# A change to a kernel

A Trainium2 kernel in raw Bass. Each change is traced through the code before it is run; then its result is given, and at the end why.

## The inputs

From the reference program:

~~~python
kernel_name = 'mk_flamingo_gated_d2_seqx_r8_a7bb2d'
~~~

The reference program's inputs, by name, type and shape:

~~~text
x: float32 [64, 64, 256]
ctx_2048: float32 [64, 64, 256]
g_xattn: float32 [2]
g_ffn: float32 [2]
L0_xattn_q_w: float32 [256, 2048]
L0_xattn_q_b: float32 [2048]
L0_xattn_k_w: float32 [256, 2048]
L0_xattn_k_b: float32 [2048]
L0_xattn_v_w: float32 [256, 2048]
L0_xattn_v_b: float32 [2048]
L0_xattn_ki_w: float32 [256, 2048]
L0_xattn_ki_b: float32 [2048]
L0_xattn_vi_w: float32 [256, 2048]
L0_xattn_vi_b: float32 [2048]
L0_xattn_o_w: float32 [2048, 256]
L0_xattn_o_b: float32 [256]
L0_xattn_nq_s: float32 [2048]
L0_xattn_nkt_s: float32 [2048]
L0_xattn_nki_s: float32 [2048]
L0_ffn_W: float32 [256, 256]
L0_ffn_b: float32 [256]
L0_ffn_lora_A: float32 [8, 16, 256]
L0_ffn_lora_B: float32 [8, 256, 16]
L0_ffn_gate_w: float32 [8, 256]
L0_ffn_gate_b: float32 [8]
L1_ffn_A: float32 [8, 64, 256]
L1_ffn_Bw: float32 [8, 256, 64]
L1_ffn_Wg: float32 [8, 256]
~~~

## The kernel

This version passes the check below. Parts that the changes do not touch are left out, as marked.

~~~python
from contextlib import ExitStack
import concourse.bass as bass
from concourse import mybir
F32 = mybir.dt.float32
F32R = mybir.dt.float32r
I32 = mybir.dt.int32
ALU = mybir.AluOpType
ACT = mybir.ActivationFunctionType
AXX = mybir.AxisListType.X
P = 128
BATCH, SEQ, D = 64, 64, 256
H, HD = 16, 128
INNER = H * HD
DC = D // P
NT = 4
GT = NT * P
NG = BATCH * SEQ // GT
E0, R0 = 8, 16
E1, R1 = 8, 64
K0 = 2
LN_EPS, RMS_EPS = 1e-5, 1e-6
LORA_SCALING, EXPERT_SCALING = 16.0 / 16.0, 64.0 / 16.0
RSQRT_SEED = 0x5F3759DF
BIG = 1e30
class Signal:
    def __init__(self, sem, per):
        self.sem, self.per = sem, per
    def wait(self, eng, g, i):
        value = g * self.per + (i + 1)
        if isinstance(g, int) and value <= 0:
            return
        eng.wait_ge(self.sem, value)
class Chain:
    def __init__(self, eng, sem):
        self.eng, self.sem, self.base, self.n = eng, sem, 0, 0
    def start(self, base):
        self.base, self.n = base, 0
    def mark(self, ins):
        self.n += 1
        ins.then_inc(self.sem, 1)
    def wait(self):
        self.eng.wait_ge(self.sem, self.base + self.n)
    def link(self, ins):
        self.mark(ins)
        self.wait()
def rsqrt(dve, chain, y, t, v):
    chain.link(dve.tensor_scalar(t.bitcast(I32), v.bitcast(I32), 1, None, ALU.logical_shift_right))
    chain.link(dve.tensor_scalar(y.bitcast(I32), t.bitcast(I32), -1.0, float(RSQRT_SEED), ALU.mult, ALU.add))
    for _ in range(3):
        chain.link(dve.tensor_tensor(t, y, y, ALU.mult))
        chain.link(dve.scalar_tensor_tensor(out=t, in0=t, scalar=-0.5, in1=v, op0=ALU.mult, op1=ALU.mult))
        chain.link(dve.scalar_tensor_tensor(out=y, in0=t, scalar=1.5, in1=y, op0=ALU.add, op1=ALU.mult))
# ... lines 53 to 58 left out
    chain.link(dve.scalar_tensor_tensor(out=t, in0=t, scalar=0.25 * D, in1=var_eps, op0=ALU.mult, op1=ALU.add))
# ... lines 60 to 66 left out
def first_attention(nc, x, ctx, g_xattn, q_w, q_b, ki_w, ki_b, vi_w, vi_b, o_w, o_b, nq_s, nki_s, x1_dram):
    CHAIN_PER = 100
    PREP_USES = 2 + 2 * 10
    PREP_BANKS = 6
    RAW_SLOTS = 3
# ... lines 72 to 76 left out
    with ExitStack() as stack:
        def sb(name, shape, dt=F32):
            return stack.enter_context(nc.sbuf_tensor(name, shape, dt))
        def sem(name):
            return stack.enter_context(nc.semaphore(name))
        def signal(name, per):
            return Signal(sem(name), per)
# ... lines 84 to 95 left out
        tg = sb("tg", [P, 2])
        obias = sb("obias", [P, D])
        xin = sb("xin", [P, NT, D])
        cin = sb("cin", [P, NT, D])
        stats = sb("stats", [P, NT, 6])
        mean = sb("mean", [P, NT])
        var_eps = sb("var_eps", [P, NT])
        rstd = sb("rstd", [P, NT])
# ... lines 104 to 135 left out
        banks = [stack.enter_context(nc.psum_tensor(f"bank{i}", [P, 512], F32)) for i in range(8)]
# ... lines 137 to 142 left out
        s_tanh = sem("s_tanh")
# ... lines 144 to 151 left out
        cin_in = signal("cin_in", 16)
# ... lines 153 to 219 left out
            def group(g, last):
                at = g if isinstance(g, int) else bass.ds(g, 1)
                def view(t):
                    return t[at] if isinstance(g, int) else t[at].rearrange("g p t d -> p (g t) d")
                if not last:
                    load_inputs(g + 1)
                x1_out.wait(sp, g - 1, 15)
                if isinstance(g, int) and g == 0:
                    sp.wait_ge(s_prepev, PREP_USES)
                    sp.wait_ge(s_wlo, 8)
                sp.dma_start(xres[:, :, :], view(x_t)).then_inc(xres_in.sem, 16)
                x1_ready.wait(sp, g, 0)
                sp.dma_start(view(x1_dram), xres[:, :, :]).then_inc(x1_out.sem, 16)
# ... lines 233 to 247 left out
            def group(g):
                xres_in.wait(pool, g, 15)
                pool.tensor_tensor(xres[:, :, :], xres[:, :, :],
                                   obias[:, :].unsqueeze(1).to_broadcast([P, NT, D]),
                                   ALU.add).then_inc(xres_ready.sem, 1)
# ... lines 253 to 329 left out
            def three(out, lhs, rhs, start, stop, **kw):
                pairs = [(0, 0), (0, 1), (1, 0)]
                for n, (a, b) in enumerate(pairs):
                    last = pe.matmul(out, lhs[a], rhs[b], start=start and n == 0, stop=stop and n == 2, **kw)
                return last
# ... lines 335 to 497 left out
        def _(dve):
# ... lines 499 to 530 left out
            def normalise(g):
                for t in range(NT):
                    last = dve.tensor_scalar(xin[:, t, :], xin[:, t, :], mean[:, t:t + 1], rstd[:, t:t + 1],
                                             ALU.subtract, ALU.mult)
                last.then_inc(xn_ready.sem, 1)
# ... lines 536 to 566 left out
            def prob_copy(g, h):
                pt_full.wait(dve, g, h)
                for q in range(2):
                    for b in range(2):
                        src = at_ps[q * SEQ:(q + 1) * SEQ, 0:2 * P].rearrange("p (t s) -> p t s", t=2)
# ... lines 572 to 596 left out
            def residual(g):
                o_full.wait(dve, g, H - 1)
                xres_ready.wait(dve, g, 0)
                for i in range(2):
                    rows = xres[:, 2 * i:2 * i + 2, :].rearrange("p t d -> p (t d)")
                    last = dve.scalar_tensor_tensor(out=rows, in0=o_ps[i][:, :], scalar=tg[:, 0:1], in1=rows,
                                                    op0=ALU.mult, op1=ALU.add)
                last.then_inc(x1_ready.sem, 1)
# ... lines 605 to 652 left out
            dve.wait_ge(s_tanh, 1)
            dve.tensor_scalar(obias[:, :], obias[:, :], tg[:, 0:1], None, ALU.mult).then_inc(s_obias, 1)
# ... lines 655 to 665 left out
            with dve.Fori(1, NG - 1) as g:
# ... lines 667 to 669 left out
                assert chain.n == CHAIN_PER, chain.n
            chain.start(done + (NG - 2) * CHAIN_PER)
            for h in range(H + ATT_LAG):
# ... lines 673 to 679 stand in the diff
    CT1 = C1 // P
    B_NT = 2 * NT
    with ExitStack() as stack:
        def sb(name, shape, dt=F32):
            return stack.enter_context(nc.sbuf_tensor(name, shape, dt))
        def sem(name):
            return stack.enter_context(nc.semaphore(name))
        def signal(name, per):
            return Signal(sem(name), per)
        def both(name, shape):
            return sb(name + "_hi", shape, F32R), sb(name + "_lo", shape, F32R)
        w0t = both("w0t", [P, DC, D])
# ... lines 692 to 698 stand in the diff
        raw_g = sb("raw_g", [E0, 2, D])
        raw_b0 = sb("raw_b0", [P, 2, E0, R0])
        raw_a1 = sb("raw_a1", [P, CT1, D])
        raw_b1 = sb("raw_b1", [P, 2, E1, R1])
        ident = sb("ident2", [P, P])
        tg = sb("tg2", [P, 4])
        tgh = sb("tgh", [P, 1])
# ... lines 706 to 718 stand in the diff
        work = sb("work", [P, NT, E0])
        pick = [sb(f"pick{i}", [P, NT, E0]) for i in range(2)]
        top = sb("top", [P, 2, NT])
        best = sb("best", [P, NT])
        gexp = sb("gexp", [P, NT])
        gw = sb("gw", [P, 2, NT])
        gates = sb("gates", [P, NT, E0])
        xg = sb("xg", [P, NT, C0])
        xgt = both("xgt", [P, GT])
        x2 = sb("x2", [P, NT, D])
        xn2 = sb("xn2", [P, NT, D])
# ... lines 730 to 744 stand in the diff
        s_raw = sem("s_rawin")
        s_gate = sem("s_gate2")
        s_tanh = sem("s_tanh2")
        s_scaled = sem("s_scaled")
        s_prep = sem("s_prep2")
        s_prep_hi = sem("s_prep_hi")
        s_prep_lo = sem("s_prep_lo")
        s_chain = sem("s_chain2")
        x1_in = signal("x1_in2", 16)
# ... lines 754 to 759 stand in the diff
        xt1_hi_ready = signal("xt1_hi_ready", 2)
        xt1_ready = signal("xt1_ready", 2)
        xa_ready = signal("xa_ready", 2)
# ... lines 763 to 774 stand in the diff
        xt3_ready = signal("xt3_ready", 2)
        lg1_ready = signal("lg1_ready", 1)
        lg1_read = signal("lg1_read", 1)
        ex1_ready = signal("ex1_ready", 1)
        hm_ready = signal("hm_ready", NT)
# ... lines 780 to 809 stand in the diff
            sp.dma_start(raw_g[:, 0, :], gate_w).then_inc(s_raw, 16)
# ... lines 811 to 823 stand in the diff
            pool.dma_start(tg[:, 0:2], g_xattn.partition_broadcast(P)).then_inc(s_gate, 16)
            pool.dma_start(tg[:, 2:4], g_ffn.partition_broadcast(P)).then_inc(s_gate, 16)
            pool.dma_start(bias0[:, :], b0.partition_broadcast(P)).then_inc(s_gate, 16)
            pool.dma_start(gbias[:, :], gate_b.partition_broadcast(P)).then_inc(s_gate, 16)
            identity(pool, s_ident, ident[:, :])
# ... lines 829 to 841 stand in the diff
                 [(0, DC * D, [t[:, :, :].rearrange("p c d -> p (c d)") for t in w0t])]),
                ([(raw_a0[:, c * P:(c + 1) * P], P, c * C0) for c in range(DC)]
# ... lines 844 to 850 stand in the diff
                   [(0, C1, [t[:, c, :] for t in a1t])]) for c in range(DC)],
                *[([(raw_b1[:, o, 2 * k:2 * k + 2, :].rearrange("p e r -> p (e r)"), P, (k - k0) * D + o * P)
# ... lines 853 to 857 left out
        def _(act):
            for o in range(2):
                act.dma_start(raw_b0[:, o, :, :], lora_b[:, o * P:(o + 1) * P, :].rearrange("e p r -> p e r")).then_inc(s_raw, 16)
                act.dma_start(raw_b1[:, o, :, :], b1[:, o * P:(o + 1) * P, :].rearrange("e p r -> p e r")).then_inc(s_raw, 16)
# ... lines 862 to 918 stand in the diff
                pairs = [(0, 0), (0, 1), (1, 0)]
                for n, (a, b) in enumerate(pairs):
                    last = pe.matmul(out, lhs[a], rhs[b], start=start and n == 0, stop=stop and n == 2, **kw)
                return last
# ... lines 923 to 928 left out
            pe.wait_ge(s_prep_lo, len(prep_uses()))
            def take(i, parts, before, name, j):
                u = PLACE[name, j]
                for back in range(len(banks), 2 * len(USES), len(banks)):
# ... lines 933 to 939 stand in the diff
                def bank(j):
                    return take(i, parts, before, name, j)
                def turned(j, src):
                    b = bank(j)
                    for t in range(2):
                        for c in range(DC):
                            last = pe.transpose(b[:, (t * DC + c) * P:(t * DC + c + 1) * P],
                                                src[:, 2 * j + t, c * P:(c + 1) * P], ident[:, :])
                    last.then_inc(full[name].sem, 1)
                if name == "xt1":
                    xn1_ready.wait(pe, g, 0)
                    for j in range(2):
                        turned(j, xn1)
                elif name == "ct":
                    cin_in.wait(pe, g, 15)
                    for j in range(2):
                        turned(j, cin)
                elif name == "xt3":
                    xn3_ready.wait(pe, g, 0)
                    for j in range(2):
                        turned(j, xn3)
                elif name == "aff":
                    xn2_ready.wait(pe, g, 0)
                    for j in range(B_NT):
                        b, t, rows = bank(j), j // 2, slice(j % 2 * SEQ, (j % 2 + 1) * SEQ)
# ... lines 965 to 978 left out
                elif name == "att":
                    for j in range(2):
                        ct_ready.wait(pe, g, j)
                        th_ready.wait(pe, g, 4 * j + 3)
# ... lines 983 to 990 left out
                        last.then_inc(full[name].sem, 1)
                elif name == "xg":
                    xg_ready.wait(pe, g, 0)
# ... lines 994 to 996 left out
                    last.then_inc(full[name].sem, 1)
                elif name == "lora":
                    xgt_ready.wait(pe, g, 0)
                    for j in range(2):
                        b = bank(j)
                        for t in range(2):
                            s = slice((2 * j + t) * P, (2 * j + t + 1) * P)
                            dst = b[:, t * D:(t + 1) * D]
                            for c in range(DC):
                                three(dst, [h[:, c, s] for h in xt1], [h[:, c, :] for h in w0t],
                                      start=c == 0, stop=False)
                            last = three(dst, [h[:, s] for h in xgt], [h[:, :] for h in b0t], start=False, stop=True)
                        last.then_inc(full[name].sem, 1)
# ... lines 1010 to 1023 stand in the diff
                            last = three(b[:, :], [h[:, c, s] for h in xt3], [h[:, c, :] for h in a1t],
                                         start=c == 0, stop=c == DC - 1)
                        last.then_inc(full[name].sem, 1)
                elif name == "hm":
                    for t in range(NT):
                        hm_ready.wait(pe, g, t)
# ... lines 1030 to 1032 left out
                        last.then_inc(full[name].sem, 1)
                elif name == "y":
                    for j in range(2):
                        b = bank(j)
                        for t in range(2):
                            hmt_ready.wait(pe, g, 2 * j + t)
                            for k in range(CT1):
                                last = three(b[:, t * D:(t + 1) * D], [h[:, 2 * j + t, k, :] for h in hmt],
                                             [h[:, k, :] for h in b1t], start=k == 0, stop=k == CT1 - 1)
                        last.then_inc(full[name].sem, 1)
# ... lines 1043 to 1203 stand in the diff
        "L1_ffn_A", "L1_ffn_Bw", "L1_ffn_Wg"]
def build(nc, a, out):
    x1 = nc.dram_tensor("x1_scratch", (NG, P, NT, D), F32, kind="Internal").ap()
# ... lines 1207 to 1226 left out
~~~

## The check

Each version is built for the chip and then run in the instruction-level simulator with its race detector on. The run must end, and the outputs must be finite and agree with the reference within bounds. A version can fail by a data race, a semaphore race, a deadlock, NaN or inf, wrong values, a read of memory that it has not written, or a refusal by the build. The simulator fills memory that was never written with NaN and refuses most reads of bytes that still belong to an earlier tile.

## Change 1, to the kernel above

~~~diff
--- before.py
+++ after.py
@@ -673,7 +673,8 @@
                 step(NG - 1, h, False, True)
             residual(NG - 1)
 def remaining_layers(nc, x1_dram, ctx, g_xattn, g_ffn, w0, b0, lora_a, lora_b, gate_w, gate_b, a1, b1, wg1, out):
-    CHAIN_PER = 97
+    CHAIN_PER = 92
+    LAG = {"A": 0, "B": 1, "C": 2}
     c_t = ctx.rearrange("b s d -> (b s) d").rearrange("(g t p) d -> g p t d", g=NG, p=P)
     out_t = out.rearrange("b s d -> (b s) d").rearrange("(g t p) d -> g p t d", g=NG, p=P)
     C0, C1 = E0 * R0, E1 * R1
@@ -692,7 +693,7 @@
         a0t = both("a0t", [P, DC, C0 + E0])
         b0t = both("b0t", [P, D])
         a1t = both("a1t", [P, DC, C1])
-        g1t = both("g1t", [P, DC, E1])
+        g1t = sb("g1t", [P, DC, E1])
         b1t = both("b1t", [P, CT1, D])
         raw_w0 = sb("raw_w0", [P, DC, D])
         raw_a0 = sb("raw_a0", [P, D])
@@ -706,13 +707,16 @@
         bias0 = sb("bias0", [P, D])
         gbias = sb("gbias", [P, E0])
         prefer = sb("prefer", [P, NT, E0])
-        x1 = sb("x1", [P, NT, D])
-        xn1 = sb("xn1", [P, NT, D])
         stats = sb("stats2", [P, NT, 6])
         mean = sb("mean2", [P, NT])
         var_eps = sb("var_eps2", [P, NT])
-        rstd = sb("rstd2", [P, NT])
         ntmp = sb("ntmp2", [P, NT])
+        rstd = [sb(f"rstd2_{n}", [P, NT]) for n in range(3)]
+        shift = [sb(f"shift{n}", [P, NT]) for n in range(3)]
+        x1 = sb("x1", [P, NT, D])
+        x1b = sb("x1b", [P, NT, D])
+        xn1 = sb("xn1", [P, NT, D])
+        xt1_f = sb("xt1_f", [P, DC, GT])
         xt1 = both("xt1", [P, DC, GT])
         xa = sb("xa", [P, NT, C0])
         lg0 = sb("lg0", [P, NT, E0])
@@ -730,15 +734,19 @@
         cin = sb("cin2", [P, NT, D])
         ct = sb("ct", [P, DC, GT])
         csum = sb("csum", [P, NT])
+        x2c = sb("x2c", [P, NT, D])
         th = sb("th", [P, B_NT, DC, D])
         x3 = sb("x3", [P, NT, D])
         xn3 = sb("xn3", [P, NT, D])
+        xt3_f = sb("xt3_f", [P, DC, GT])
         xt3 = both("xt3", [P, DC, GT])
         lg1 = sb("lg1", [P, NT, E1])
         ex1 = sb("ex1", [P, NT, E1])
         coef = sb("coef", [P, NT, E1])
         hm = sb("hm", [P, NT, C1])
+        hmt_f = sb("hmt_f", [P, NT, CT1, P])
         hmt = both("hmt", [P, NT, CT1, P])
+        result = sb("result", [P, NT, D])
         banks = [stack.enter_context(nc.psum_tensor(f"ban2k{i}", [P, 512], F32)) for i in range(8)]
         s_ident = sem("s_ident2")
         s_const = sem("s_const")
@@ -754,6 +762,7 @@
         cin_in = signal("cin_in2", 16)
         out_sent = signal("out_sent", 16)
         x1b_ready = signal("x1b_ready", 1)
+        scales = [signal(f"scales{n}", 1) for n in range(3)]
         xn1_ready = signal("xn1_ready", 1)
         xn2_ready = signal("xn2_ready", 1)
         xn3_ready = signal("xn3_ready", 1)
@@ -763,12 +772,13 @@
         lg0_ready = signal("lg0_ready", 2)
         gap_ready = signal("gap_ready", 1)
         gexp_ready = signal("gexp_ready", 1)
-        gates_ready = signal("gates_ready", 1)
         xg_ready = signal("xg_ready", 1)
         xgt_hi_ready = signal("xgt_hi_ready", 1)
         xgt_ready = signal("xgt_ready", 1)
         x2_ready = signal("x2_ready", 2)
         ct_ready = signal("ct_ready", 2)
+        csum_ready = signal("csum_ready", 1)
+        x2c_ready = signal("x2c_ready", 1)
         th_ready = signal("th_ready", B_NT)
         x3_ready = signal("x3_ready", 2)
         xt3_hi_ready = signal("xt3_hi_ready", 2)
@@ -780,30 +790,36 @@
         hmt_hi_ready = signal("hmt_hi_ready", NT)
         hmt_ready = signal("hmt_ready", NT)
         y_ready = signal("y_ready", 2)
-        RING = [("xt1", 2, "A", xt1_ready), ("ct", 2, "B", ct_ready), ("aff", B_NT, "B", th_ready),
-                ("xa", 2, "A", lg0_ready), ("att", 2, "B", x3_ready), ("xg", 1, "A", xgt_ready),
-                ("xt3", 2, "B", xt3_ready), ("lora", 2, "A", x2_ready), ("lg", 1, "B", lg1_read),
-                ("h", NT, "B", hm_ready), ("hm", NT, "B", hmt_ready), ("y", 2, "B", y_ready)]
+        RING = [("xt1", 2, "A", xt1_hi_ready), ("ct", 2, "B", ct_ready), ("aff", B_NT, "B", th_ready),
+                ("xa", 2, "A", lg0_ready), ("xt3", 2, "C", xt3_hi_ready), ("lg", 1, "C", lg1_read),
+                ("h", NT, "C", hm_ready), ("xg", 1, "A", xgt_ready), ("hm", NT, "C", hmt_hi_ready),
+                ("lora", 2, "A", x2_ready), ("y", 2, "C", y_ready), ("att", 2, "B", x3_ready)]
         full = {name: signal(f"{name}_full", n) for name, n, _, _ in RING}
         USES = [(name, i, part, read) for name, n, part, read in RING for i in range(n)]
         PLACE = {(name, i): u for u, (name, i, _, _) in enumerate(USES)}
         assert len(USES) % len(banks) == 0
         def bank_of(name, i):
             return banks[PLACE[name, i] % len(banks)]
+        def token_major(bank):
+            return bank[:, :].rearrange("p (t c n) -> p t c n", t=2, c=DC)
+        def feature_major(buf, i):
+            return buf[:, :, 2 * i * P:2 * (i + 1) * P].rearrange("p c (t n) -> p t c n", t=2)
         block = stack.enter_context(nc.Block())
         @block.sync
         def _(sp):
             def at(t, g):
                 return t[g] if isinstance(g, int) else t[bass.ds(g, 1)].rearrange("g p t d -> p (g t) d")
             def load_x1(g):
-                x2_ready.wait(sp, g - 1, 1)
+                xn1_ready.wait(sp, g - 1, 0)
+                x1b_ready.wait(sp, g - 1, 0)
                 sp.dma_start(x1[:, :, :], at(x1_dram, g)).then_inc(x1_in.sem, 16)
             def load_ctx(g):
-                x3_ready.wait(sp, g - 1, 1)
+                th_ready.wait(sp, g - 1, B_NT - 1)
+                csum_ready.wait(sp, g - 1, 0)
                 sp.dma_start(cin[:, :, :], at(c_t, g)).then_inc(cin_in.sem, 16)
             def store(g):
                 y_ready.wait(sp, g, 1)
-                sp.dma_start(at(out_t, g), x3[:, :, :]).then_inc(out_sent.sem, 16)
+                sp.dma_start(at(out_t, g), result[:, :, :]).then_inc(out_sent.sem, 16)
             load_x1(0)
             sp.dma_start(raw_w0[:, :, :], w0.rearrange("(c p) d -> p c d", p=P)).then_inc(s_raw, 16)
             sp.dma_start(raw_a0[:, :], lora_a.rearrange("e r d -> (e r) d")).then_inc(s_raw, 16)
@@ -811,13 +827,15 @@
             sp.dma_start(raw_g[:, 1, :], wg1).then_inc(s_raw, 16)
             load_ctx(0)
             load_x1(1)
-            with sp.Fori(1, NG - 1) as i:
+            load_x1(2)
+            load_ctx(1)
+            with sp.Fori(2, NG - 1) as i:
+                load_x1(i + 1)
                 load_ctx(i)
-                load_x1(i + 1)
-                store(i - 1)
+                store(i - 2)
             load_ctx(NG - 1)
-            store(NG - 2)
-            store(NG - 1)
+            for g in range(NG - 3, NG):
+                store(g)
             out_sent.wait(sp, NG - 1, 15)
         @block.gpsimd
         def _(pool):
@@ -829,13 +847,42 @@
             for e in range(E0):
                 pool.memset(prefer[:, :, e:e + 1], float(E0 - e)).then_inc(s_const, 1)
             pool.wait_ge(s_scaled, 1)
-            def group(g):
-                xn1_ready.wait(pool, g, 0)
-                pool.tensor_tensor(x1[:, :, :], x1[:, :, :], bias0[:, :].unsqueeze(1).to_broadcast([P, NT, D]),
+            def biased(g):
+                x1_in.wait(pool, g, 15)
+                x2_ready.wait(pool, g - 1, 1)
+                pool.tensor_tensor(x1b[:, :, :], x1[:, :, :], bias0[:, :].unsqueeze(1).to_broadcast([P, NT, D]),
                                    ALU.add).then_inc(x1b_ready.sem, 1)
-            group(0)
-            with pool.Fori(1, NG) as g:
-                group(g)
+            def low_parts(g, whole, parts, hi_ready, ready):
+                for j in range(2):
+                    hi_ready.wait(pool, g, j)
+                    hi, lo = [feature_major(h, j) for h in parts]
+                    pool.tensor_tensor(lo, feature_major(whole, j), hi.bitcast(F32), ALU.subtract).then_inc(ready.sem, 1)
+            def iteration(i, parts):
+                if "A" in parts:
+                    low_parts(i, xt1_f, xt1, xt1_hi_ready, xt1_ready)
+                if "B" in parts:
+                    csum_ready.wait(pool, i - 1, 0)
+                    x2_ready.wait(pool, i - 1, 1)
+                    x3_ready.wait(pool, i - 2, 1)
+                    pool.tensor_tensor(x2c[:, :, :], x2[:, :, :], csum[:, :].unsqueeze(2).to_broadcast([P, NT, D]),
+                                       ALU.add).then_inc(x2c_ready.sem, 1)
+                if "C" in parts:
+                    low_parts(i - 2, xt3_f, xt3, xt3_hi_ready, xt3_ready)
+                    for t in range(NT):
+                        hmt_hi_ready.wait(pool, i - 2, t)
+                        hi, lo, whole = [h[:, t, :, :].rearrange("p k n -> p (k n)") for h in (*hmt, hmt_f)]
+                        pool.tensor_tensor(lo, whole, hi.bitcast(F32), ALU.subtract).then_inc(hmt_ready.sem, 1)
+            biased(0)
+            iteration(0, "A")
+            biased(1)
+            iteration(1, "AB")
+            biased(2)
+            with pool.Fori(2, NG - 1) as i:
+                iteration(i, "ABC")
+                biased(i + 1)
+            iteration(NG - 1, "ABC")
+            iteration(NG, "BC")
+            iteration(NG + 1, "C")
         def prep_uses():
             return [
                 ([(raw_w0[:, o, c * P:(c + 1) * P], P, c * D + o * P) for c in range(DC) for o in range(2)],
@@ -844,7 +891,7 @@
                  + [(raw_g[:, w, c * P:(c + 1) * P], E0, DC * C0 + (w * DC + c) * E0) for w in range(2) for c in range(DC)],
                  [(c * C0, C0, [t[:, c, 0:C0] for t in a0t]) for c in range(DC)]
                  + [(DC * C0 + c * E0, E0, [t[:, c, C0:C0 + E0] for t in a0t]) for c in range(DC)]
-                 + [(DC * C0 + DC * E0, DC * E1, [t[:, :, :].rearrange("p c e -> p (c e)") for t in g1t])]),
+                 + [(DC * C0 + DC * E0, DC * E1, [g1t[:, :, :].rearrange("p c e -> p (c e)")])]),
                 ([(raw_b0[:, o, :, :].rearrange("p e r -> p (e r)"), P, o * P) for o in range(2)],
                  [(0, D, [t[:, :] for t in b0t])]),
                 *[([(raw_a1[:, r, c * P:(c + 1) * P], P, r * P) for r in range(CT1)],
@@ -862,57 +909,73 @@
             act.dma_start(raw_a1[:, :, :], a1.rearrange("e r d -> (e r) d").rearrange("(c p) d -> p c d", p=P)).then_inc(s_raw, 16)
             act.wait_ge(s_gate, 64)
             act.activation(tg[:, :], tg[:, :], ACT.Tanh).then_inc(s_tanh, 1)
+            def normalise(g, n, src, dst, ready):
+                scales[n].wait(act, g, 0)
+                for t in range(NT):
+                    last = act.activation(dst[:, t, :], src[:, t, :], ACT.Identity, scale=rstd[n][:, t:t + 1],
+                                          bias=shift[n][:, t:t + 1])
+                last.then_inc(ready.sem, 1)
+            def turned(g, name, whole, hi, ready):
+                for i in range(2):
+                    full[name].wait(act, g, i)
+                    for dst in (whole, hi):
+                        if dst is not None:
+                            last = act.activation(feature_major(dst, i), token_major(bank_of(name, i)), ACT.Copy)
+                    last.then_inc(ready.sem, 1)
+            def iteration(i, parts, last=False):
+                a, b, c = i, i - 1, i - 2
+                if "A" in parts:
+                    turned(a, "xt1", xt1_f, xt1[0], xt1_hi_ready)
+                if "B" in parts:
+                    turned(b, "ct", ct, None, ct_ready)
+                for j in range(B_NT):
+                    if "B" in parts:
+                        full["aff"].wait(act, b, j)
+                        act.activation(th[:, j, :, :].rearrange("p c d -> p (c d)"), bank_of("aff", j)[:, :], ACT.Tanh,
+                                       scale=0.5 * float(SEQ) ** -0.5).then_inc(th_ready.sem, 1)
+                    if "C" in parts and j == B_NT - 3:
+                        normalise(c, 2, x3, xn3, xn3_ready)
+                if "A" in parts:
+                    for j in range(2):
+                        full["xa"].wait(act, a, j)
+                        act.activation(xa[:, 2 * j:2 * j + 2, :],
+                                       bank_of("xa", j)[:, 0:2 * (C0 + E0)].rearrange("p (t n) -> p t n", t=2)[:, :, 0:C0],
+                                       ACT.Copy).then_inc(xa_ready.sem, 1)
+                if "C" in parts:
+                    turned(c, "xt3", xt3_f, xt3[0], xt3_hi_ready)
+                if "A" in parts:
+                    gap_ready.wait(act, a, 0)
+                    act.activation(gexp[:, :], best[:, :], ACT.Exp).then_inc(gexp_ready.sem, 1)
+                if "C" in parts:
+                    lg1_ready.wait(act, c, 0)
+                    act.activation(ex1[:, :, :], lg1[:, :, :], ACT.Exp).then_inc(ex1_ready.sem, 1)
+                if "A" in parts:
+                    full["xg"].wait(act, a, 0)
+                    act.activation(xgt[0][:, :], bank_of("xg", 0)[:, :], ACT.Copy).then_inc(xgt_hi_ready.sem, 1)
+                if "C" in parts:
+                    for t in range(NT):
+                        full["hm"].wait(act, c, t)
+                        for dst in (hmt_f, hmt[0]):
+                            end = act.activation(dst[:, t, :, :].rearrange("p k n -> p (k n)"), bank_of("hm", t)[:, :],
+                                                 ACT.Copy)
+                        end.then_inc(hmt_hi_ready.sem, 1)
+                if "A" in parts:
+                    if not last:
+                        normalise(a + 1, 0, x1, xn1, xn1_ready)
+                    normalise(a, 1, x2, xn2, xn2_ready)
+            normalise(0, 0, x1, xn1, xn1_ready)
             for u, (_, parts) in enumerate(prep_uses()):
                 act.wait_ge(s_prep, u + 1)
-                for at, n, (hi, _) in parts:
-                    last = act.activation(hi, banks[u][:, at:at + n], ACT.Copy)
-                last.then_inc(s_prep_hi, 1)
-            def copies(g, name, dst, ready):
-                for i in range(2):
-                    full[name].wait(act, g, i)
-                    act.activation(dst[:, :, 2 * i * P:2 * (i + 1) * P].rearrange("p c (t n) -> p t c n", t=2),
-                                   bank_of(name, i)[:, :].rearrange("p (t c n) -> p t c n", t=2, c=DC),
-                                   ACT.Copy).then_inc(ready.sem, 1)
-            def stage(name, g):
-                if name == "xt1":
-                    copies(g, name, xt1[0], xt1_hi_ready)
-                elif name == "ct":
-                    copies(g, name, ct, ct_ready)
-                elif name == "aff":
-                    for b in range(B_NT):
-                        full[name].wait(act, g, b)
-                        act.activation(th[:, b, :, :].rearrange("p c d -> p (c d)"), bank_of(name, b)[:, :], ACT.Tanh,
-                                       scale=0.5 * float(SEQ) ** -0.5).then_inc(th_ready.sem, 1)
-                elif name == "xa":
-                    for i in range(2):
-                        full[name].wait(act, g, i)
-                        act.activation(xa[:, 2 * i:2 * i + 2, :],
-                                       bank_of(name, i)[:, 0:2 * (C0 + E0)].rearrange("p (t n) -> p t n", t=2)[:, :, 0:C0],
-                                       ACT.Copy).then_inc(xa_ready.sem, 1)
-                    gap_ready.wait(act, g, 0)
-                    act.activation(gexp[:, :], best[:, :], ACT.Exp).then_inc(gexp_ready.sem, 1)
-                elif name == "xg":
-                    full[name].wait(act, g, 0)
-                    act.activation(xgt[0][:, :], bank_of(name, 0)[:, :], ACT.Copy).then_inc(xgt_hi_ready.sem, 1)
-                elif name == "xt3":
-                    copies(g, name, xt3[0], xt3_hi_ready)
-                elif name == "lg":
-                    lg1_ready.wait(act, g, 0)
-                    act.activation(ex1[:, :, :], lg1[:, :, :], ACT.Exp).then_inc(ex1_ready.sem, 1)
-                elif name == "hm":
-                    for t in range(NT):
-                        full[name].wait(act, g, t)
-                        act.activation(hmt[0][:, t, :, :].rearrange("p k n -> p (k n)"), bank_of(name, t)[:, :],
-                                       ACT.Copy).then_inc(hmt_hi_ready.sem, 1)
-            def iteration(i, parts):
-                for name, _, part, _ in RING:
-                    if part in parts:
-                        stage(name, i if part == "A" else i - 1)
+                for at, n, dst in parts:
+                    end = act.activation(dst[0], banks[u][:, at:at + n], ACT.Copy)
+                end.then_inc(s_prep_hi, 1)
             iteration(0, "A")
             iteration(1, "AB")
-            with act.Fori(2, NG) as i:
-                iteration(i, "AB")
-            iteration(NG, "B")
+            with act.Fori(2, NG - 1) as i:
+                iteration(i, "ABC")
+            iteration(NG - 1, "ABC", last=True)
+            iteration(NG, "BC")
+            iteration(NG + 1, "C")
         @block.tensor
         def _(pe):
             def three(out, lhs, rhs, start, stop, **kw):
@@ -933,7 +996,7 @@
                     v, it = (u - back) % len(USES), i - (0 if back <= u else (back - u - 1) // len(USES) + 1)
                     prev, k, part, read = USES[v]
                     if part in (parts if back <= u else before):
-                        read.wait(pe, it if part == "A" else it - 1, k)
+                        read.wait(pe, it - LAG[part], k)
                         break
                 return banks[u % len(banks)]
             def stage(name, g, i, parts, before):
@@ -1010,14 +1073,15 @@
                 elif name == "lg":
                     b = bank(0)
                     for t in range(NT):
-                        xt3_ready.wait(pe, g, t // 2)
+                        xt3_hi_ready.wait(pe, g, t // 2)
                         s = slice(t * P, (t + 1) * P)
                         for c in range(DC):
-                            last = three(b[:, t * E1:(t + 1) * E1], [h[:, c, s] for h in xt3],
-                                         [h[:, c, :] for h in g1t], start=c == 0, stop=c == DC - 1)
+                            last = pe.matmul(b[:, t * E1:(t + 1) * E1], xt3_f[:, c, s], g1t[:, c, :],
+                                             start=c == 0, stop=c == DC - 1)
                     last.then_inc(full[name].sem, 1)
                 elif name == "h":
                     for t in range(NT):
+                        xt3_ready.wait(pe, g, t // 2)
                         b = bank(t)
                         s = slice(t * P, (t + 1) * P)
                         for c in range(DC):
@@ -1043,161 +1107,142 @@
             def iteration(i, parts, before):
                 for name, _, part, _ in RING:
                     if part in parts:
-                        stage(name, i if part == "A" else i - 1, i, parts, before)
+                        stage(name, i - LAG[part], i, parts, before)
             iteration(0, "A", "")
             iteration(1, "AB", "A")
-            iteration(2, "AB", "AB")
+            iteration(2, "ABC", "AB")
             with pe.Fori(3, NG) as i:
-                iteration(i, "AB", "AB")
-            iteration(NG, "B", "AB")
+                iteration(i, "ABC", "ABC")
+            iteration(NG, "BC", "ABC")
+            iteration(NG + 1, "C", "BC")
         @block.vector
         def _(dve):
             chain = Chain(dve, s_chain)
-            dve.wait_ge(s_tanh, 1)
-            dve.tensor_scalar(bias0[:, :], bias0[:, :], tg[:, 2:3], None, ALU.mult).then_inc(s_scaled, 1)
-            chain.mark(dve.tensor_scalar(tgh[:, :], tg[:, 1:2], 0.5, None, ALU.mult))
-            for u, (_, parts) in enumerate(prep_uses()):
-                dve.wait_ge(s_prep_hi, u + 1)
-                for at, n, (hi, lo) in parts:
-                    last = dve.tensor_tensor(lo, banks[u][:, at:at + n], hi.bitcast(F32), ALU.subtract)
-                last.then_inc(s_prep_lo, 1)
-            dve.wait_ge(s_const, E0)
-            chain.wait()
             def wide(v):
                 return v.unsqueeze(2).to_broadcast([P, NT, E0])
-            def layernorm(src, dst, ready):
+            def layernorm(g, n, src):
                 for t in range(NT):
                     chain.mark(dve.bn_stats(stats[:, t, :], src[:, t, :]))
                 chain.wait()
                 moments(dve, chain, mean[:, :], var_eps[:, :], ntmp[:, :], stats)
-                rsqrt(dve, chain, rstd[:, :], ntmp[:, :], var_eps[:, :])
-                for t in range(NT):
-                    last = dve.tensor_scalar(dst[:, t, :], src[:, t, :], mean[:, t:t + 1], rstd[:, t:t + 1],
-                                             ALU.subtract, ALU.mult)
-                last.then_inc(ready.sem, 1)
-            def low_parts(g, name, parts, hi_ready, ready):
-                for j in range(2):
-                    hi_ready.wait(dve, g, j)
-                    hi, lo = [h[:, :, 2 * j * P:2 * (j + 1) * P].rearrange("p c (t n) -> p t c n", t=2) for h in parts]
-                    dve.tensor_tensor(lo, bank_of(name, j)[:, :].rearrange("p (t c n) -> p t c n", t=2, c=DC),
-                                      hi.bitcast(F32), ALU.subtract).then_inc(ready.sem, 1)
+                rsqrt(dve, chain, rstd[n][:, :], ntmp[:, :], var_eps[:, :])
+                dve.scalar_tensor_tensor(out=shift[n][:, :], in0=mean[:, :], scalar=-1.0, in1=rstd[n][:, :],
+                                         op0=ALU.mult, op1=ALU.mult).then_inc(scales[n].sem, 1)
+                scales[n].wait(dve, g, 0)
             def first_of_largest(values, top, pick):
                 chain.link(dve.tensor_reduce(top, values, AXX, ALU.max))
                 chain.link(dve.tensor_tensor(work[:, :, :], values, wide(top), ALU.is_ge))
                 chain.link(dve.tensor_tensor(work[:, :, :], work[:, :, :], prefer[:, :, :], ALU.mult))
                 chain.link(dve.tensor_reduce(best[:, :], work[:, :, :], AXX, ALU.max))
                 chain.link(dve.tensor_tensor(pick, work[:, :, :], wide(best[:, :]), ALU.is_equal))
-            def stage(name, g):
-                if name == "xt1":
-                    low_parts(g, name, xt1, xt1_hi_ready, xt1_ready)
-                elif name == "ct":
-                    cin_in.wait(dve, g, 15)
-                    chain.link(dve.tensor_reduce(csum[:, :], cin[:, :, :], AXX, ALU.add))
-                    chain.link(dve.tensor_scalar(csum[:, :], csum[:, :], tgh[:, 0:1], None, ALU.mult))
-                    for t in range(NT):
-                        chain.mark(dve.tensor_scalar(x2[:, t, :], x2[:, t, :], csum[:, t:t + 1], None, ALU.add))
-                elif name == "xa":
-                    for j in range(2):
-                        xa_ready.wait(dve, g, j)
-                        src = bank_of(name, j)[:, 0:2 * (C0 + E0)].rearrange("p (t n) -> p t n", t=2)[:, :, C0:C0 + E0]
-                        dve.tensor_tensor(lg0[:, 2 * j:2 * j + 2, :], src,
-                                          gbias[:, :].unsqueeze(1).to_broadcast([P, 2, E0]),
-                                          ALU.add).then_inc(lg0_ready.sem, 1)
-                    lg0_ready.wait(dve, g, 1)
-                    first_of_largest(lg0[:, :, :], top[:, 0, :], pick[0][:, :, :])
-                    chain.link(dve.scalar_tensor_tensor(out=lg0[:, :, :], in0=pick[0][:, :, :], scalar=-BIG,
-                                                        in1=lg0[:, :, :], op0=ALU.mult, op1=ALU.add))
-                    first_of_largest(lg0[:, :, :], top[:, 1, :], pick[1][:, :, :])
-                    dve.tensor_tensor(best[:, :], top[:, 1, :], top[:, 0, :], ALU.subtract).then_inc(gap_ready.sem, 1)
-                    gexp_ready.wait(dve, g, 0)
-                    chain.link(dve.tensor_scalar(gw[:, 1, :], gexp[:, :], 1.0, None, ALU.add))
-                    chain.link(dve.reciprocal(gw[:, 0, :], gw[:, 1, :]))
-                    chain.link(dve.tensor_tensor(gw[:, 1, :], gexp[:, :], gw[:, 0, :], ALU.mult))
-                    for k in range(K0):
-                        chain.link(dve.tensor_tensor(pick[k][:, :, :], pick[k][:, :, :], wide(gw[:, k, :]), ALU.mult))
-                    chain.link(dve.tensor_tensor(gates[:, :, :], pick[0][:, :, :], pick[1][:, :, :], ALU.add))
-                    dve.tensor_tensor(xg[:, :, :].rearrange("p t (e r) -> p (t e) r", r=R0),
-                                      xa[:, :, :].rearrange("p t (e r) -> p (t e) r", r=R0),
-                                      gates[:, :, :].rearrange("p t e -> p (t e)").unsqueeze(2).to_broadcast([P, NT * E0, R0]),
-                                      ALU.mult).then_inc(xg_ready.sem, 1)
-                elif name == "att":
-                    for j in range(2):
-                        full[name].wait(dve, g, j)
-                        rows = slice(2 * j, 2 * j + 2)
-                        if j == 0:
-                            chain.wait()
-                            out_sent.wait(dve, g - 1, 15)
-                        dve.scalar_tensor_tensor(out=x3[:, rows, :].rearrange("p t d -> p (t d)"), in0=bank_of(name, j)[:, :],
-                                                 scalar=tgh[:, 0:1], in1=x2[:, rows, :].rearrange("p t d -> p (t d)"),
-                                                 op0=ALU.mult, op1=ALU.add).then_inc(x3_ready.sem, 1)
-                    x3_ready.wait(dve, g, 1)
-                    layernorm(x3, xn3, xn3_ready)
-                elif name == "xg":
-                    xgt_hi_ready.wait(dve, g, 0)
-                    dve.tensor_tensor(xgt[1][:, :], bank_of(name, 0)[:, :], xgt[0][:, :].bitcast(F32),
+            def context_sum(g):
+                cin_in.wait(dve, g, 15)
+                chain.link(dve.tensor_reduce(csum[:, :], cin[:, :, :], AXX, ALU.add))
+                dve.tensor_scalar(csum[:, :], csum[:, :], tgh[:, 0:1], None, ALU.mult).then_inc(csum_ready.sem, 1)
+            def mixture_gates(g):
+                for j in range(2):
+                    xa_ready.wait(dve, g, j)
+                    src = bank_of("xa", j)[:, 0:2 * (C0 + E0)].rearrange("p (t n) -> p t n", t=2)[:, :, C0:C0 + E0]
+                    dve.tensor_tensor(lg0[:, 2 * j:2 * j + 2, :], src,
+                                      gbias[:, :].unsqueeze(1).to_broadcast([P, 2, E0]),
+                                      ALU.add).then_inc(lg0_ready.sem, 1)
+                lg0_ready.wait(dve, g, 1)
+                first_of_largest(lg0[:, :, :], top[:, 0, :], pick[0][:, :, :])
+                chain.link(dve.scalar_tensor_tensor(out=lg0[:, :, :], in0=pick[0][:, :, :], scalar=-BIG,
+                                                    in1=lg0[:, :, :], op0=ALU.mult, op1=ALU.add))
+                first_of_largest(lg0[:, :, :], top[:, 1, :], pick[1][:, :, :])
+                dve.tensor_tensor(best[:, :], top[:, 1, :], top[:, 0, :], ALU.subtract).then_inc(gap_ready.sem, 1)
+                gexp_ready.wait(dve, g, 0)
+                chain.link(dve.tensor_scalar(gw[:, 1, :], gexp[:, :], 1.0, None, ALU.add))
+                chain.link(dve.reciprocal(gw[:, 0, :], gw[:, 1, :]))
+                chain.link(dve.tensor_tensor(gw[:, 1, :], gexp[:, :], gw[:, 0, :], ALU.mult))
+                for k in range(K0):
+                    chain.mark(dve.tensor_tensor(pick[k][:, :, :], pick[k][:, :, :], wide(gw[:, k, :]), ALU.mult))
+                chain.wait()
+                chain.link(dve.tensor_tensor(gates[:, :, :], pick[0][:, :, :], pick[1][:, :, :], ALU.add))
+                dve.tensor_tensor(xg[:, :, :].rearrange("p t (e r) -> p (t e) r", r=R0),
+                                  xa[:, :, :].rearrange("p t (e r) -> p (t e) r", r=R0),
+                                  gates[:, :, :].rearrange("p t e -> p (t e)").unsqueeze(2).to_broadcast([P, NT * E0, R0]),
+                                  ALU.mult).then_inc(xg_ready.sem, 1)
+            def expert_scale(g):
+                full["lg"].wait(dve, g, 0)
+                dve.tensor_copy(coef[:, :, :], bank_of("lg", 0)[:, 0:NT * E1].rearrange(
+                    "p (t e) -> p t e", t=NT)).then_inc(lg1_read.sem, 1)
+                lg1_read.wait(dve, g, 0)
+                first_of_largest(coef[:, :, :], top[:, 0, :], pick[0][:, :, :])
+                dve.tensor_tensor(lg1[:, :, :], coef[:, :, :], wide(top[:, 0, :]), ALU.subtract).then_inc(lg1_ready.sem, 1)
+                ex1_ready.wait(dve, g, 0)
+                chain.link(dve.tensor_reduce(best[:, :], ex1[:, :, :], AXX, ALU.add))
+                chain.link(dve.reciprocal(gw[:, 0, :], best[:, :]))
+                chain.link(dve.scalar_tensor_tensor(out=coef[:, :, :], in0=pick[0][:, :, :], scalar=EXPERT_SCALING,
+                                                    in1=wide(gw[:, 0, :]), op0=ALU.mult, op1=ALU.mult))
+            def chosen_expert(g):
+                for t in range(NT):
+                    full["h"].wait(dve, g, t)
+                    dve.tensor_tensor(hm[:, t, :].rearrange("p (e r) -> p e r", e=E1),
+                                      bank_of("h", t)[:, :].rearrange("p (e r) -> p e r", e=E1),
+                                      coef[:, t, :].unsqueeze(2).to_broadcast([P, E1, R1]),
+                                      ALU.mult).then_inc(hm_ready.sem, 1)
+            def residual(g, name, dst, gate, src, ready):
+                for j in range(2):
+                    full[name].wait(dve, g, j)
+                    new, old = [v[:, 2 * j:2 * j + 2, :].rearrange("p t d -> p (t d)") for v in (dst, src)]
+                    dve.scalar_tensor_tensor(out=new, in0=bank_of(name, j)[:, :], scalar=gate, in1=old,
+                                             op0=ALU.mult, op1=ALU.add).then_inc(ready.sem, 1)
+            def iteration(i, parts, last=False):
+                a, b, c = i, i - 1, i - 2
+                if "B" in parts:
+                    context_sum(b)
+                if "A" in parts:
+                    mixture_gates(a)
+                if "C" in parts:
+                    expert_scale(c)
+                    chosen_expert(c)
+                if "A" in parts:
+                    xgt_hi_ready.wait(dve, a, 0)
+                    dve.tensor_tensor(xgt[1][:, :], bank_of("xg", 0)[:, :], xgt[0][:, :].bitcast(F32),
                                       ALU.subtract).then_inc(xgt_ready.sem, 1)
-                elif name == "xt3":
-                    low_parts(g, name, xt3, xt3_hi_ready, xt3_ready)
-                elif name == "lora":
-                    x1b_ready.wait(dve, g, 0)
-                    for j in range(2):
-                        full[name].wait(dve, g, j)
-                        rows = slice(2 * j, 2 * j + 2)
-                        dve.scalar_tensor_tensor(out=x2[:, rows, :].rearrange("p t d -> p (t d)"), in0=bank_of(name, j)[:, :],
-                                                 scalar=tg[:, 2:3], in1=x1[:, rows, :].rearrange("p t d -> p (t d)"),
-                                                 op0=ALU.mult, op1=ALU.add).then_inc(x2_ready.sem, 1)
-                    x2_ready.wait(dve, g, 1)
-                    layernorm(x2, xn2, xn2_ready)
-                elif name == "lg":
-                    full[name].wait(dve, g, 0)
-                    dve.tensor_copy(coef[:, :, :], bank_of(name, 0)[:, 0:NT * E1].rearrange(
-                        "p (t e) -> p t e", t=NT)).then_inc(lg1_read.sem, 1)
-                    lg1_read.wait(dve, g, 0)
-                    first_of_largest(coef[:, :, :], top[:, 0, :], pick[0][:, :, :])
-                    dve.tensor_tensor(lg1[:, :, :], coef[:, :, :], wide(top[:, 0, :]), ALU.subtract).then_inc(lg1_ready.sem, 1)
-                    ex1_ready.wait(dve, g, 0)
-                    chain.link(dve.tensor_reduce(best[:, :], ex1[:, :, :], AXX, ALU.add))
-                    chain.link(dve.reciprocal(gw[:, 0, :], best[:, :]))
-                    chain.link(dve.scalar_tensor_tensor(out=coef[:, :, :], in0=pick[0][:, :, :], scalar=EXPERT_SCALING,
-                                                        in1=wide(gw[:, 0, :]), op0=ALU.mult, op1=ALU.mult))
-                elif name == "h":
-                    for t in range(NT):
-                        full[name].wait(dve, g, t)
-                        dve.tensor_tensor(hm[:, t, :].rearrange("p (e r) -> p e r", e=E1),
-                                          bank_of(name, t)[:, :].rearrange("p (e r) -> p e r", e=E1),
-                                          coef[:, t, :].unsqueeze(2).to_broadcast([P, E1, R1]),
-                                          ALU.mult).then_inc(hm_ready.sem, 1)
-                elif name == "hm":
-                    for t in range(NT):
-                        hmt_hi_ready.wait(dve, g, t)
-                        hi, lo = [h[:, t, :, :].rearrange("p k n -> p (k n)") for h in hmt]
-                        dve.tensor_tensor(lo, bank_of(name, t)[:, :], hi.bitcast(F32), ALU.subtract).then_inc(hmt_ready.sem, 1)
-                elif name == "y":
-                    for j in range(2):
-                        full[name].wait(dve, g, j)
-                        rows = x3[:, 2 * j:2 * j + 2, :].rearrange("p t d -> p (t d)")
-                        dve.scalar_tensor_tensor(out=rows, in0=bank_of(name, j)[:, :], scalar=tg[:, 3:4], in1=rows,
-                                                 op0=ALU.mult, op1=ALU.add).then_inc(y_ready.sem, 1)
-            def next_norm(g):
-                x1_in.wait(dve, g, 15)
-                layernorm(x1, xn1, xn1_ready)
-            def iteration(i, parts, last=False):
-                for name, _, part, _ in RING:
-                    if part in parts:
-                        stage(name, i if part == "A" else i - 1)
-                    if name == "h" and not last:
-                        next_norm(i + 1)
-            next_norm(0)
+                    if not last:
+                        x1_in.wait(dve, a + 1, 15)
+                        layernorm(a + 1, 0, x1)
+                    x1b_ready.wait(dve, a, 0)
+                    x2c_ready.wait(dve, a - 1, 0)
+                    residual(a, "lora", x2, tg[:, 2:3], x1b, x2_ready)
+                    x2_ready.wait(dve, a, 1)
+                    layernorm(a, 1, x2)
+                if "C" in parts:
+                    out_sent.wait(dve, c - 1, 15)
+                    residual(c, "y", result, tg[:, 3:4], x3, y_ready)
+                if "B" in parts:
+                    x2c_ready.wait(dve, b, 0)
+                    y_ready.wait(dve, b - 1, 1)
+                    residual(b, "att", x3, tgh[:, 0:1], x2c, x3_ready)
+                    x3_ready.wait(dve, b, 1)
+                    layernorm(b, 2, x3)
+            x1_in.wait(dve, 0, 15)
+            layernorm(0, 0, x1)
+            dve.wait_ge(s_tanh, 1)
+            dve.tensor_scalar(bias0[:, :], bias0[:, :], tg[:, 2:3], None, ALU.mult).then_inc(s_scaled, 1)
+            chain.mark(dve.tensor_scalar(tgh[:, :], tg[:, 1:2], 0.5, None, ALU.mult))
+            for u, (_, parts) in enumerate(prep_uses()):
+                dve.wait_ge(s_prep_hi, u + 1)
+                for at, n, dst in parts:
+                    if len(dst) == 2:
+                        end = dve.tensor_tensor(dst[1], banks[u][:, at:at + n], dst[0].bitcast(F32), ALU.subtract)
+                end.then_inc(s_prep_lo, 1)
+            dve.wait_ge(s_const, E0)
+            chain.wait()
             iteration(0, "A")
             iteration(1, "AB")
             done = chain.n
             with dve.Fori(2, NG - 1) as i:
                 chain.start(done + (i - 2) * CHAIN_PER)
-                iteration(i, "AB")
+                iteration(i, "ABC")
                 assert chain.n == CHAIN_PER, chain.n
             chain.start(done + (NG - 3) * CHAIN_PER)
-            iteration(NG - 1, "AB", last=True)
-            iteration(NG, "B", last=True)
+            iteration(NG - 1, "ABC", last=True)
+            iteration(NG, "BC")
+            iteration(NG + 1, "C")
 _INS = ["x", "ctx_2048", "g_xattn", "g_ffn", "L0_xattn_q_w", "L0_xattn_q_b", "L0_xattn_ki_w", "L0_xattn_ki_b",
         "L0_xattn_vi_w", "L0_xattn_vi_b", "L0_xattn_o_w", "L0_xattn_o_b", "L0_xattn_nq_s", "L0_xattn_nki_s",
         "L0_ffn_W", "L0_ffn_b", "L0_ffn_lora_A", "L0_ffn_lora_B", "L0_ffn_gate_w", "L0_ffn_gate_b",
~~~

### Trace

1. The hunks in order.
 - Constants: `CHAIN_PER` 97→92 and `LAG` A0/B1/C2.
 - Buffers: `g1t` becomes one fp32 tensor. New are `rstd[3]`, `shift[3]`, `x1b`, `xt1_f`, `x2c`, `xt3_f`, `hmt_f`, `result`.
 - Signals: `scales[3]`, `csum_ready`, `x2c_ready` added; `gates_ready` dropped.
 - `RING`: reordered into three parts, with new release signals.
 - SP: loads and stores rescheduled.
 - Pool: `biased`, the low parts and `x2c`.
 - ACT: `normalise`, whole and high copies, new order.
 - PE: `take` uses `LAG`; `lg` is one fp32 matmul.
 - DVE: rewritten around a, b, c.

2. Space and operands. In fp32 elements per partition:
 - weights 6192, raws 3584, ident/bias/small about 490;
 - x1, x1b, xn1, xt1_f 4096; xt1 2048; xa, xg and xgt 2048; gate scratch 184;
 - x2, xn2, cin, ct, x2c 5120; th 4096; x3, xn3 2048; xt3_f and xt3 3072;
 - lg1, ex1, coef 96; hm 2048; hmt_f and hmt 6144; result 1024.
 
 The sum is about 42,300, or 169 KB, well below 208 KiB. Does Pool touch PSUM anywhere? `low_parts` reads `feature_major(whole, j)` and `hi`, `x2c` reads x2 and csum: all SBUF.

3. Chain count. A layernorm is 4 + M (moments) + 2 + 9. The old loop had ct 6, gates 17, expert 8 and three layernorms, 45+3M: 76+3M = 97, so M = 7. The new loop has csum 1, gates 5+1+5+3+2+1 = 17, expert 5+3 = 8 and 45+21: total 92. NG = 8, so the Fori runs i = 2..6, five trips, and `chain.start(done + (NG - 3) * CHAIN_PER)` matches.

4. Bank ring. Uses: xt1 0-1, ct 2-3, aff 4-11, xa 12-13, xt3 14-15, lg 16, h 17-20, xg 21, hm 22-25, lora 26-27, y 28-29, att 30-31; 32 in all, a multiple of 8.
 - Middle trip: xt1_0 waits for hm_2 of i-3 through `hmt_hi_ready`; ct waits for lora; aff_0 for y; xt3 for aff_2; h_3 (20) for xa_0 by `lg0_ready`; lora for h_1; y_1 for xg by `xgt_ready`.
 - The early releases xt1_hi, xt3_hi and hmt_hi are sound because ACT makes both copies before the increment and Pool reads only `*_f` and the high copies, not the bank.
 - i = 2 with before "AB": xt1_0 skips 24 and 16 (C) and finds 8, aff_4, as `th_ready(0,4)`.
 - i = 9 with before "BC": xt3_0 finds 30, att, as `x3_ready(7,0)`; h_1 finds its own previous use, since lora was absent.
 - ACT and DVE on one bank: xa is ordered by `xa_ready`, xg by `xgt_hi_ready`, so they do not collide.

5. Prep. `g1t` has a one-element dst; ACT writes `dst[0]` and DVE skips it. Is `end` still fresh in that unit? Yes, the a0t entries set it. DVE waits `s_prep_hi` u+1 before `s_prep_lo`, so PE also sees `g1t` finished.

6. Norm scales. May DVE overwrite `rstd[0]` while ACT still reads it? `layernorm(a + 1, 0, x1)` follows `x1_in` a+1, whose load waited `xn1_ready.wait(sp, g - 1, 0)`. For `rstd[1]` no direct wait stands. The path is `xn2_ready.wait(pe, g, 0)` in aff(a-1), then PE xa(a), then ACT, then `xa_ready`, which DVE awaits in `mixture_gates(a)`, before layernorm(a,1). The same path protects x2 from ACT's earlier read. For `rstd[2]` and x3, `full["lg"]` of c implies xt3(c), hence `xn3_ready(c)`.

7. Other buffers.
 - x1: the load waits both ACT (`xn1_ready`) and Pool (`x1b_ready`); bn_stats precedes scales.
 - x1b: `x2_ready` g-1 guards its overwrite.
 - x2: DVE's lora write waits `x2c_ready.wait(dve, a - 1, 0)`, covering Pool.
 - csum: written at i for b after att(b-1) waited x2c_ready(b-1).
 - x2c: Pool waits `x3_ready` i-2.
 - x3: att waits `y_ready` b-1.
 - result: `out_sent.wait(dve, c - 1, 15)`.
 - cin: th_ready(g-1,7) follows PE's ct and aff work; `csum_ready` covers DVE.

8. Split copies. Could Pool write xt1 lo(a) under PE's lora(a-1)? Pool waits for xt1_hi_ready(a), which follows full xt1(a), which follows lora(a-1) on PE; the Trainium skill's TensorE page says matmuls start and complete in program order. `xt1_f` is rewritten only after Pool's earlier read reached PE as `xt1_ready`; the xa wait for it is in left-out lines, so that use is taken as unchanged. `xt3_f` and `hmt_f` close by the printed `xt3_ready` wait in h and the `hmt_ready` wait in y. ct and th are rewritten after full signals that follow att(b-1). hm(c) is rewritten after y(c-1) was consumed.

9. Cycles, prologue. DVE does layernorm(0,0), tanh scale, prep. ACT's `normalise(0, 0, ...)` waits only on the first. Pool `biased(0)` releases load_x1(1), needed by layernorm(1,0). load_x1(2) needs xn1(1), at the end of ACT trip 0, and x1b(1), which needs x2(0): all trip 0. load_ctx(1) needs th(0,7) and csum(0), trip 1, while its users are in trip 2. Of the cin loads DVE trip 1 needs only cin(0).

10. Cycles, middle trip i.
 - load_x1(i+1) needs x1b(i), produced after trip i-1, and DVE asks for it late in trip i.
 - DVE gates wait for gexp; ACT must first do xt3(c), whose PE banks need aff_2 and aff_3 only.
 - h waits for Pool's xt3 low; Pool first needs csum(i-1), at the start of DVE trip i, and x3(i-2), at the end of trip i-1.
 - chosen_expert waits for h, before xg on PE; xgt low comes next; ACT hm follows xg; PE lora, y, att matches DVE lora, y, att.
 
 No loop of waits forms.

11. Last trips. SP's loop issues x1 up to 7 and ctx up to 6, then load_ctx(7) and stores 5, 6, 7. DVE trip 7 wants out_sent(4), issued at SP i = 6; trips 8 and 9 want 5 and 6. Store 5 stands behind load_ctx(7), which needs th(6,7) and csum(6) of trip 7. Initial negative groups give value 0, skipped; the Fori case i = 2 gives (i-3)·16+16 = 0, met at once.

12. Semaphore overlap. Could two loads share `x1_in` ambiguously? Load g+1 follows xn1(g) and x1b(g), so both users have passed wait g. `cin_in` is the same through th and csum. Store g follows y(g), which waited out_sent(g-1).

13. Values. x·rstd + (−mean·rstd) equals the old form; scale and bias as [P,1] pointers are legal on ScalarE. `shift` is complete before `scales` and read only after it. x3 = att·tgh + (x2 + csum), result = y·tg3 + x3: unchanged algebra. The fp32 `lg` product loses nothing against the three-term split. The four column groups in its bank run one after another, so each `start` clears only finished groups' bits.

14. Weighing. No fault was found in the printed lines. The riskiest access is DVE rewriting x2 and `rstd[1]` with no direct wait on ACT's reads; it is closed by `xn2_ready.wait(pe, g, 0)` followed by `xa_ready.wait(dve, g, j)`. A missed cross-engine cycle among the three overlapped groups is the main remaining doubt. The forecast is a pass.

Verdict before the run: it passes the check (chance of passing: 86 in 100).

### Result

The version passed the check.

## Why change 1 passed

A near version failed with a data race:

~~~text
RaceCondition: Single-core race (core 0)
WRITE(x3) without proper synchronization with prior op READ(x3) which is DVE instruction #2314, but this WRITE is only synchronized with DVE instructions through #2313.
Prior Instruction I-8336 : DVE TensorScalarPtr wait:S[y_full]>=R[DVE_tmp_8333] out=[dt.float32@result_set:[[1024, 128], [1, 512]]] in=[dt.float32@ban2k4_set:[[512, 128], [1, 512]], dt.float32@tg2_set+3:[[4, 128], [1, 1]], dt.float32@x3_set:[[1024, 128], [1, 512]]] op0=AluOpType.mult reverse0=False op1=AluOpType.add reverse1=False apply_transpose=False is_tensor_scalar_addr=False is_scalar_tensor_tensor=True is_tensor_tensor_scan=False negate_second_output=False  update:S[y_ready]++1
[cut]
~~~

From that version to this one:

~~~diff
--- before.py
+++ after.py
@@ -1216,4 +1216,5 @@
                 if "B" in parts:
                     x2c_ready.wait(dve, b, 0)
+                    y_ready.wait(dve, b - 1, 1)
                     residual(b, "att", x3, tgh[:, 0:1], x2c, x3_ready)
                     x3_ready.wait(dve, b, 1)
~~~

The three groups now overlap on one vector queue, and x3 is shared between them. In trip i, `residual(c, "y", result, tg[:, 3:4], x3, y_ready)` reads x3 of group i-2. Directly after it, `residual(b, "att", x3, tgh[:, 0:1], x2c, x3_ready)` overwrites x3 for group i-1. Since b-1 equals c, `y_ready.wait(dve, b - 1, 1)` waits for the count 2(i-2)+2, so both reads of x3 have completed before the first write.

The near version lacks only that line. Its message names the read I-8336: it writes `result` at offset 0 and reads `ban2k4` and x3 at offset 0. Use 28, y_0, sits in bank 28 mod 8 = 4, so this is the j = 0 half of the "y" residual. The unordered write is likely the j = 0 half of "att". `x2c_ready`, full "att" and `out_sent` of c-1 do not show this read complete.

The message shows the rule: the checker does not order two vector instructions on the same bytes by queue order alone, even for a write after a read. The vector page's measured hazards are reads after writes; harm on a chip from the near version is not run. The old kernel updated x3 in place, and its next "att" was covered by `out_sent.wait(dve, g - 1, 15)`.

The trace in hindsight. The forecast was right. Step 7 decided it with "x3: att waits `y_ready` b-1", the exact line whose absence made the near version race, though it gave that line no working and did not note that b-1 is c of the same trip. Recounted and holding: 92 chain marks with M = 7, 32 bank uses, about 42,300 elements per partition, `th_ready(0,4)` at i = 2, `x3_ready(7,0)` at i = 9. Step 14 ranked x2 and `rstd[1]` as riskiest; their path through `xn2_ready` and `xa_ready` holds, but the run shows the x3 overwrite as the tight place. Step 8 rested on left-out lines for the xa wait. The pass settles, in the simulator, step 14's doubt about a cross-engine cycle.

To carry over. When software pipelining puts one group's last read of a buffer and the next group's write of it side by side on the same vector queue, look for a wait on the reader's own completion signal with the reader's group index; the checker does not count queue order.
